# A change to a kernel

A Trainium2 kernel in raw Bass. Each change is traced through the code before it is run; then its result is given, and at the end why.

## The inputs

The reference program's inputs, by name, type and shape:

~~~text
L0_attn_x: float32 [4, 1024, 128]
L0_attn_w_qkv: float32 [384, 128]
L0_attn_b_qkv: float32 [384]
L0_attn_w_lepe: float32 [128, 1, 3]
L0_attn_b_lepe: float32 [128]
L0_ffn_g_shared: float32 [128]
L0_ffn_W1_s: float32 [2, 128, 512]
L0_ffn_b1_s: float32 [2, 512]
L0_ffn_W2_s: float32 [2, 512, 128]
L0_ffn_b2_s: float32 [2, 128]
L0_ffn_g_routed: float32 [128]
L0_ffn_W1_r: float32 [8, 128, 512]
L0_ffn_b1_r: float32 [8, 512]
L0_ffn_W2_r: float32 [8, 512, 128]
L0_ffn_b2_r: float32 [8, 128]
L0_ffn_centroids: float32 [128, 8]
~~~

## The kernel

This version passes the check below. Parts that the changes do not touch are left out, as marked.

~~~python
import concourse.bass as bass
from concourse import mybir
from contextlib import ExitStack
P = 128
C = 128
B, T = 4, 1024
NTOK = B * T
TILES = NTOK // P
BT = T // P
H, D = 16, 8
HG, J = 4, 4
GF = J * D
HID = 512
HT = HID // P
ES, ER = 2, 8
E = ES + ER
CH = 512
NCH = NTOK // CH
CT = CH // P
SCALE = float(D) ** -0.5
# ... lines 21 to 26 left out
AX = mybir.AxisListType
def wait_apart(eng, sem, value, passed):
    eng.wait_ge(sem, value)
    eng.sem_inc(passed, 1)
class Chain:
    def __init__(self, eng, sem, base=0, passed=None):
        self.eng, self.sem, self.base, self.n, self.passed = eng, sem, base, 0, passed
    def did(self, ins):
        ins.then_inc(self.sem, 1)
        self.n += 1
        return ins
    def settle(self, apart=False):
        self.eng.wait_ge(self.sem, self.base + self.n)
        if apart:
            self.eng.sem_inc(self.passed, 1)
def prologue(nc, keep, ffn, io, psum):
    QT = BT
    STEPS = 4
    with ExitStack() as ctx:
        def sb(name, shape, dt=F32):
            return ctx.enter_context(nc.sbuf_tensor(name, shape, dt))
        def sem(name):
            return ctx.enter_context(nc.semaphore(name))
# ... lines 50 to 82 left out
        passed = sem("p_passed")
# ... lines 84 to 90 left out
        own = sem("p_own")
# ... lines 92 to 101 left out
        xnT_out = sem("p_xnT_out")
        xrT_full = sem("p_xrT_full")
        xrT_out = sem("p_xrT_out")
# ... lines 105 to 114 left out
        def _(sp):
            x_v = io["x"].rearrange("b (t p) c -> b p t c", p=P)
            for i in range(2):
                sp.dma_start(x_q[i][:, :, :], x_v[i, :, :, :]).then_inc(x_in[i], 16)
                if i == 0:
                    sp.dma_start(ident[:, :], io["ident"]).then_inc(const_in, 16)
                    sp.dma_start(gains[:, :], io["gains"]).then_inc(const_in, 16)
                    sp.dma_start(cent[:, :], io["cent"]).then_inc(const_in, 16)
                    sp.dma_start(rank[:, :, :], io["rank"]).then_inc(const_in, 16)
            sp.dma_start(w1_in[0][:, :], io["w1"][:, 0, :]).then_inc(w1_ld[0], 16)
            sp.dma_start(w1_in[1][:, :], io["w1"][:, 1, :]).then_inc(w1_ld[1], 16)
            for i in range(2):
                sp.wait_ge(xn_ok, QT * (i + 1))
                sp.dma_start(x_q[i][:, :, :], x_v[2 + i, :, :, :]).then_inc(x_in[i], 16)
            with sp.Fori(1, E // 2) as pair:
                for i in range(2):
                    wait_apart(sp, w1_used, pair * 2 + i - 1, passed)
                    sp.dma_start(w1_in[i][:, :], io["w1"][:, bass.ds(pair * 2 + i, 1), :]
                                 .rearrange("p a n -> p (a n)")).then_inc(w1_ld[i], 16)
            sp.wait_ge(gateT_ok, 1)
            for h in range(2):
                sp.dma_start(io["gate_scratch"][h * P:(h + 1) * P, :], gateT[:, h, :]).then_inc(gateT_st, 16)
            sp.wait_ge(gateT_st, 32)
        @block.gpsimd
        def _(pool):
            for i in range(2):
                pool.dma_start(w2_in[i][:, :], io["w2"][:, i, :]).then_inc(w2_ld[i], 16)
            def split_pair(pair, more):
                for i in range(2):
# ... lines 144 to 146 left out
                    wait_apart(pool, w2_ld[i], 16 * (pair + 1), passed)
# ... lines 148 to 150 left out
                    if more:
                        wait_apart(pool, w2_used, e + 1, passed)
                        pool.dma_start(w2_in[i][:, :], io["w2"][:, bass.ds(e + 2, 1), :]
                                       .rearrange("p a n -> p (a n)")).then_inc(w2_ld[i], 16)
            with pool.Fori(0, E // 2 - 1) as pair:
                split_pair(pair, True)
# ... lines 157 to 162 stand in the diff
                    own_steps = Chain(dve, own, b * STEPS, passed)
                    dve.wait_ge(x_in[i], 16 * (pair + 1))
                    for t in range(QT):
                        last = nc.vector.bn_stats(st[:, t, :], x_q[i][:, t, :])
                    own_steps.did(last)
                    own_steps.settle(apart=True)
                    for t in range(QT):
                        last = nc.vector.bn_aggr(mv[:, t, :], st[:, t, :])
                    own_steps.did(last)
                    own_steps.settle()
# ... lines 173 to 190 left out
                    for h in range(2):
# ... lines 192 to 195 left out
                        nc.vector.tensor_tensor(ffn["xrl"][:, cols], tr_r[h][:, :],
                                                ffn["xrh"][:, cols].bitcast(F32), ALU.subtract).then_inc(xrT_out, 1)
# ... lines 198 to 219 left out
            for k in range(2):
                src = score if k == 0 else left
# ... lines 222 to 229 left out
                r.did(nc.vector.tensor_tensor(pick[k][:, :, :], hit[:, :, :], wide(best[:, :]), ALU.is_equal))
                r.settle()
                if k == 0:
                    r.did(nc.vector.scalar_tensor_tensor(left[:, :, :], pick[0][:, :, :], -4.0, score[:, :, :],
                                                         ALU.mult, ALU.add))
                    r.settle()
            r.did(nc.vector.tensor_tensor(pick[0][:, :, :], pick[0][:, :, :], pick[1][:, :, :], ALU.add))
            r.settle()
            r.did(nc.vector.tensor_tensor(gate[:, :, :], pick[0][:, :, :], score[:, :, :], ALU.mult))
            r.settle()
            nc.vector.tensor_tensor(gate[:, :, :], gate[:, :, :], wide(rtotal[:, :]), ALU.mult).then_inc(gate_ok, 1)
            dve.wait_ge(gateT_full, 2)
# ... lines 242 to 247 stand in the diff
                    act.wait_ge(var_ok, b + 1)
                    nc.scalar.activation(sd[:, :], var_eps[:, :], ACT.Sqrt).then_inc(sd_ok, 1)
# ... lines 250 to 255 left out
                    for h in range(2):
                        act.wait_ge(xnT_full, 2 * b + h + 1 + 4)
                        nc.scalar.activation(xnT[:, bass.ds(b * T + h * CH, CH)], tr_n[h][:, :],
                                             ACT.Copy).then_inc(xnT_out, 1)
            act.wait_ge(logit_ok, 1)
            nc.scalar.activation(th[:, :, :], logit[:, 0:TILES * ER].rearrange("p (t e) -> p t e", e=ER),
                                 ACT.Tanh, scale=0.5).then_inc(th_ok, 1)
        @block.tensor
        def _(pe):
            pe.wait_ge(const_in, 64)
            pe.sem_inc(xnT_full, 4)
            with pe.Fori(0, B // 2) as pair:
                for i in range(2):
# ... lines 269 to 287 stand in the diff
            last.then_inc(logit_ok, 1)
            pe.wait_ge(gate_ok, 1)
# ... lines 290 to 293 left out
def experts(nc, keep, ffn, io, psum):
    NQ = E * HT
    NY = 1 + ER
    LAG = 3
    HB = 4
    TAIL_AT, CONV_AT = 10, 22
    with ExitStack() as ctx:
        def sb(name, shape, dt=F32):
            return ctx.enter_context(nc.sbuf_tensor(name, shape, dt))
        def sem(name):
            return ctx.enter_context(nc.semaphore(name))
# ... lines 305 to 326 left out
        passed = sem("f_passed")
# ... lines 328 to 337 left out
        pool_own = sem("f_pool_own")
        tail_ok = sem("f_tail_ok")
        aux_full = sem("f_aux_full")
# ... lines 341 to 343 left out
        rest_st = sem("f_rest_st")
# ... lines 345 to 347 left out
        conv_ok = sem("f_conv_ok")
# ... lines 349 to 359 left out
        def _(sp):
            for dst, src in ((b1, "b1"), (b2, "b2"), (wv, "wv"), (cols, "cols")):
                sp.dma_start(dst[:, :], io[src]).then_inc(const_in, 16)
# ... lines 363 to 365 left out
            def load_x(c):
                sp.dma_start(x_c[:, :, :], x_v[bass.ds(c, 1), :, :, :].rearrange("a p t c -> p (a t) c"))\
                  .then_inc(x_c_in, 16)
            def store_rest(c):
                wait_apart(sp, rest_ok, c + 1, passed)
                sp.dma_start(rest_v[bass.ds(c, 1), :, :, :].rearrange("a p t c -> p (a t) c"), rest[:, :, :])\
                  .then_inc(rest_st, 16)
            def body(c, par, tail):
                for y in range(1, NY):
                    wait_apart(sp, y_out, c * NY + (y if y <= 2 else y + 1), passed)
                    src = gate_v[bass.ds(c, 1), y - 1, :, :]
                    sp.dma_start(gates[gate_slot(y)][:, :].rearrange("p (t n) -> p t n", n=P),
                                 src.broadcast_to([P, CT, P])).then_inc(gates_in[gate_slot(y)], 16)
# ... lines 379 to 391 stand in the diff
                toks = bass.ds(c * CH, CH)
                m = slice(ht * P, (ht + 1) * P)
                bank = hid_ps[q % HB]
                pe.wait_ge(gelu_ok, c * NQ + q + 1)
                nc.tensor.matmul(bank[:, :], ffn["w1h"][:, e, m], ffn["xrh"][:, toks], start=True, stop=False)
                nc.tensor.matmul(bank[:, :], ffn["w1h"][:, e, m], ffn["xrl"][:, toks], start=False, stop=False)
                nc.tensor.matmul(bank[:, :], ffn["w1l"][:, e, m], ffn["xrh"][:, toks], start=False, stop=True)\
                  .then_inc(hid_full, 1)
            def down(c, par, q):
                e, ht = q // HT, q % HT
                y = max(0, e - ES + 1)
                first, last = q in (0, *range(ES * HT, NQ, HT)), ht == HT - 1 and e >= ES - 1
                bank = y_ps[(par + y) % 2]
# ... lines 405 to 412 left out
            def tail_transposes(c):
                pe.wait_ge(tail_ok, c + 1)
                pe.wait_ge(v_ok, 2 * (c // 2) + 2)
                for bank, src in ((aux[0], silu_g), (aux[1], lepe_g)):
                    for t in range(CT):
                        last = nc.tensor.transpose(bank[:, t * P:(t + 1) * P], src[:, t * P:(t + 1) * P], ident[:, :])
                    last.then_inc(aux_full, 1)
            def v_product(b, after):
                pe.wait_ge(silu_out, after)
                pe.wait_ge(rest_ok, after)
# ... lines 423 to 436 left out
            tail_transposes(NCH - 1)
        @block.scalar
        def _(act):
            act.sem_inc(gelu_ok, HB)
            act.wait_ge(const_in, 64)
            def tanh_part(c, par):
# ... lines 443 to 449 stand in the diff
                for q in range(NQ):
                    act.wait_ge(hid_full, c * NQ + q + 1)
# ... lines 452 to 456 left out
                    if q == TAIL_AT + 1 and tail:
                        silu_part(c - 1)
# ... lines 459 to 465 stand in the diff
            tanh_part(NCH - 1, 1)
            silu_part(NCH - 1)
        @block.vector
# ... lines 469 to 474 stand in the diff
            nc.vector.tensor_tensor(b2s[:, :], b2[:, 0:1], b2[:, 1:2], ALU.add).then_inc(ready, 1)
            dve.wait_ge(ready, 2)
# ... lines 477 to 483 left out
            def output(c, par, y):
                dve.wait_ge(down_ok, c * NQ + (ES + y) * HT + HB)
                bank = y_ps[(par + y) % 2]
                if y == 0:
                    nc.vector.scalar_tensor_tensor(acc[par][:, :], bank[:, :], b2s[:, 0:1],
                                                   xnT[:, bass.ds(c * CH, CH)], ALU.add, ALU.add)\
# ... lines 490 to 493 left out
                if y > 2 or not (type(c) is int and c == 0):
                    dve.wait_ge(acc_ok, c * ER + y - 2)
# ... lines 496 to 504 stand in the diff
                dve.wait_ge(v_ok, 2 * b + 2)
                dve.wait_ge(tail_ok, tails)
# ... lines 507 to 512 left out
                nc.vector.scalar_tensor_tensor(lepe[:, :], v_pad[:, 2:T + 2], cols[:, 2:3], lepe[:, :],
                                               ALU.mult, ALU.add).then_inc(conv_ok, 1)
# ... lines 515 to 526 left out
            rest_part(NCH - 1)
        @block.gpsimd
        def _(pool):
# ... lines 530 to 534 left out
            def tail_part(c, par):
                wait_apart(pool, tanh_ok, c + 1, passed)
# ... lines 537 to 547 stand in the diff
                if tail:
# ... lines 549 to 552 left out
            tail_part(NCH - 1, 1)
def attention(nc, keep, io, psum):
    N = B * HG
    KT = T // P
# ... lines 557 to 570 stand in the diff
        def sem(name):
            return ctx.enter_context(nc.semaphore(name))
# ... lines 573 to 576 left out
        cosine = sb("cosine", [P, KT, D // 2])
        sine = sb("sine", [P, KT, D // 2])
        pre = sb("pre", [P, KT, W])
        expd = sb("expd", [P, KT, 2 * GF])
        feat = sb("feat", [P, KT, 2 * J, D])
        rope = [sb(f"rope{i}", [P, KT, 2 * J, D // 2]) for i in range(4)]
        turned = sb("turned", [P, KT, 2 * J, D])
        stage = [sb(f"stage{i}", [P, KT, 2 * J, ROWS], F32R) for i in range(2)]
        v_raw = [sb(f"v_raw{i}", [P, KT, J, D]) for i in range(2)]
        v_st = [sb(f"v_st{i}", [P, KT, J, ROWS]) for i in range(2)]
        k_raw = [sb(f"k_raw{i}", [P, T], F32R) for i in range(2)]
        q_raw = [sb(f"q_raw{i}", [P, T], F32R) for i in range(2)]
# ... lines 589 to 603 stand in the diff
        passed = sem("a_passed")
# ... lines 605 to 610 left out
        pool_own = sem("a_pool_own")
        front_ok = sem("a_front_ok")
        raw_ok = sem("a_raw_ok")
        qmask_in = [sem(f"a_qmask_in{i}") for i in range(2)]
        kmask_in = [sem(f"a_kmask_in{i}") for i in range(2)]
        max_full = sem("a_max_full")
        max_ok = sem("a_max_ok")
        shift_ok = sem("a_shift_ok")
        q_sh_ok = sem("a_q_sh_ok")
        v_st_ok = sem("a_v_st_ok")
        s_full = sem("a_s_full")
        exp_ok = sem("a_exp_ok")
        pv_ok = sem("a_pv_ok")
        pv_out = sem("a_pv_out")
        rsum_ok = sem("a_rsum_ok")
        attn_ok = sem("a_attn_ok")
        res_ok = sem("a_res_ok")
# ... lines 628 to 630 left out
        block = ctx.enter_context(nc.Block())
        def items(eng, body):
            for n in (-2, -1, 0):
                body(n, n % 2)
# ... lines 635 to 652 stand in the diff
            if f:
                out += [(AT_QKV[h], "qkv", h) for h in range(2)]
            if a:
                out += [(AT_SHIFT1, "shift", 1)]
            if a:
                out += [(SLOTS // 2 + 5, "out", 0)]
            if m:
# ... lines 660 to 667 stand in the diff
        @block.sync
        def _(sp):
            for dst, src in ((w_all, "wqkv"), (bias, "bqkv"), (cosine, "cosine"), (sine, "sine")):
                sp.dma_start(dst[:, :, :], io[src]).then_inc(const_in, 16)
            rest_v = io["rest_scratch"].rearrange("(b t p) (g f) -> p b g t f", p=P, t=KT, f=GF)
            out_v = io["out"].rearrange("b (h t p) (g f) -> p b g h t f", p=P, t=CT, f=GF)
            def body(n, par):
# ... lines 675 to 681 stand in the diff
                if m:
                    wait_apart(sp, raw_ok, 4 * (n + 2), passed)
                    if a:
                        sp.wait_ge(s_full, SLOTS * n)
# ... lines 686 to 705 stand in the diff
            items(sp, body)
            for h in range(2):
# ... lines 708 to 713 stand in the diff
            pool.wait_ge(const_in, 64)
            def front(f, par, base):
                own = Chain(pool, pool_own, base, passed)
                if not (type(f) is int and f < 2):
                    wait_apart(pool, pre_ok, 2 * (f - 1), passed)
                nc.gpsimd.tensor_copy(x_cur[par][:, :], xnT[:, bass.ds((f // HG) * T, T)]).then_inc(cur_ok, 1)
                nc.gpsimd.tensor_copy(w_cur[par][:, :], w_all[:, bass.ds(f % HG, 1), :]
                                      .rearrange("p a n -> p (a n)")).then_inc(cur_ok, 1)
                pool.wait_ge(exp_f_ok, f + 1)
                wait_apart(pool, pre_ok, 2 * (f + 1), passed)
                qk = pre[:, :, 0:2 * GF]
                flat = feat[:, :, :, :].rearrange("p t j d -> p t (j d)")
                own.did(nc.gpsimd.tensor_scalar(flat, qk, 0.0, None, ALU.max))
                own.did(nc.gpsimd.tensor_scalar(expd[:, :, :], expd[:, :, :], 1.0, None, ALU.min))
                nc.gpsimd.tensor_copy(v_raw[par][:, :, :, :].rearrange("p t j d -> p t (j d)"),
                                      pre[:, :, 2 * GF:W]).then_inc(front_ok, 1)
                own.settle()
                own.did(nc.gpsimd.tensor_tensor(flat, flat, expd[:, :, :], ALU.add))
                own.settle()
                cos_w = cosine[:, :, :].rearrange("p t (a d) -> p t a d", a=1).broadcast_to([P, KT, 2 * J, D // 2])
                sin_w = sine[:, :, :].rearrange("p t (a d) -> p t a d", a=1).broadcast_to([P, KT, 2 * J, D // 2])
                even, odd = feat[:, :, :, 0:D:2], feat[:, :, :, 1:D:2]
                for dst, src, table in ((0, even, cos_w), (1, odd, sin_w), (2, even, sin_w), (3, odd, cos_w)):
                    own.did(nc.gpsimd.tensor_tensor(rope[dst][:, :, :, :], src, table, ALU.mult))
                own.settle()
                own.did(nc.gpsimd.tensor_tensor(turned[:, :, :, 0:D:2], rope[0][:, :, :, :], rope[1][:, :, :, :],
                                                ALU.subtract))
                own.did(nc.gpsimd.tensor_tensor(turned[:, :, :, 1:D:2], rope[2][:, :, :, :], rope[3][:, :, :, :],
                                                ALU.add))
                own.settle(apart=True)
                if not (type(f) is int and f < 2):
                    wait_apart(pool, q_sh_ok, 2 * (f - 1), passed)
                st = stage[par]
                own.did(nc.gpsimd.tensor_copy(st[:, :, :, HI0:D].rearrange("p t j d -> p (t j) d"),
                                              turned[:, :, :, :].rearrange("p t j d -> p (t j) d")))
                own.did(nc.gpsimd.tensor_copy(st[:, :, 0:J, THIRD:THIRD + D], turned[:, :, 0:J, :]))
                own.did(nc.gpsimd.tensor_copy(st[:, :, J:2 * J, SECOND:SECOND + D], turned[:, :, J:2 * J, :]))
                own.settle()
                nc.gpsimd.tensor_tensor(st[:, :, 0:J, SECOND:SECOND + D], turned[:, :, 0:J, :],
                                        st[:, :, 0:J, HI0:D].bitcast(F32), ALU.subtract).then_inc(front_ok, 1)
                nc.gpsimd.tensor_tensor(st[:, :, J:2 * J, THIRD:THIRD + D], turned[:, :, J:2 * J, :],
                                        st[:, :, J:2 * J, HI0:D].bitcast(F32), ALU.subtract).then_inc(front_ok, 1)
# ... lines 756 to 764 stand in the diff
                own.did(nc.gpsimd.tensor_tensor(stage[par][:, ts, 0:J, SHIFT + 1:SHIFT + 2], src,
                                                hi.bitcast(F32), ALU.subtract))
                own.settle()
                pool.sem_inc(shift_ok, 1)
                assert own.n == POOL_MAX
            def values(m, par):
                if not (type(m) is int and m < 2):
                    pool.wait_ge(pv_ok, GROUPS * (m - 1) + 2)
                wait_apart(pool, front_ok, 3 * m + 1, passed)
                nc.gpsimd.tensor_copy(v_st[par][:, :, :, 0:D].rearrange("p t j d -> p (t j) d"),
                                      v_raw[par][:, :, :, :].rearrange("p t j d -> p (t j) d")).then_inc(v_st_ok, 1)
            def combine(n, par, h, base):
                own = Chain(pool, pool_own, base, passed)
                pool.wait_ge(attn_ok, 2 * n + h + 1)
                pool.wait_ge(rest_in[par], 16 * (n // 2 + 1))
                if not (type(n) is int and n == 0):
                    pool.wait_ge(res_st[h], 16 * n)
                a_v = attn[h][:, :, :, :].rearrange("p t j d -> p t (j d)")
                gate = silu_t[:, bass.ds((n // HG) * KT + h * CT, CT), bass.ds((n % HG) * GF, GF)]
                own.did(nc.gpsimd.tensor_tensor(result[h][:, :, :], a_v, gate, ALU.mult))
# ... lines 785 to 798 stand in the diff
                if f:
                    front(n + 2, par, base)
                    base = base + POOL_FRONT
                if m:
                    values(n + 1, 1 - par)
                if a:
                    combine(n, par, 0, base)
                    base = base + POOL_OUT
# ... lines 807 to 814 stand in the diff
            pe.wait_ge(ready, 5)
            pe.sem_inc(pv_ok, 2)
            def score(n, par, s):
                qh, kt, j = s // (KT * J), s // J % KT, s % J
                if s == 0:
                    pe.wait_ge(kmask_in[par], 16 * J * (n // 2 + 1))
# ... lines 821 to 827 stand in the diff
                if g == 0:
# ... lines 829 to 850 stand in the diff
                        pe.wait_ge(cur_ok, 2 * (n + 3))
                    if kind in "kq":
                        pe.wait_ge(front_ok, 3 * (n + 3))
# ... lines 854 to 860 stand in the diff
                        if kind == "qkv":
                            last = nc.tensor.matmul(bank[:, t * W:(t + 1) * W], x_cur[par][:, tile * P:(tile + 1) * P],
                                                    w_cur[par][:, :], start=True, stop=True)
                            continue
                        if kind == "out":
                            src = pv_sb[:, t * P:(t + 1) * P]
                        else:
                            st = stage[par if kind != "shift" or part == 1 else 1 - par]
                            heads = slice(J, 2 * J) if kind == "k" else slice(0, J)
                            src = st[:, tile, heads, :].rearrange("p j r -> p (j r)").bitcast(F32)
                        last = nc.tensor.transpose(bank[:, t * P:(t + 1) * P], src, ident[:, :])
# ... lines 872 to 897 stand in the diff
                    if kind == "qkv" and part == 1:
                        act.wait_ge(pre_ok, 2 * (n + 3))
                        nc.scalar.activation(expd[:, :, :], pre[:, :, 0:2 * GF], ACT.Exp).then_inc(exp_f_ok, 1)
                    if kind in ("k", "q", "shift"):
                        act.wait_ge(round_full, r + 1)
# ... lines 903 to 909 stand in the diff
                        nc.scalar.activation(dst[:, part * CH:(part + 1) * CH], bank[:, :], ACT.Copy)\
                          .then_inc(q_sh_ok if kind == "shift" else raw_ok, 1)
                        done = (2 * (n + (part == 0)) + part + 1) if kind == "shift" \
                            else 4 * (n + 2) + 2 * (kind == "q") + part + 1
                        act.wait_ge(q_sh_ok if kind == "shift" else raw_ok, done)
# ... lines 915 to 928 stand in the diff
                nc.vector.memset(stage[i][:, :, :, SHIFT:ROWS].bitcast(F32), 0.0).then_inc(ready, 1)
            nc.vector.memset(q_mask[0][:, :, :].bitcast(F32), 0.0)
            for i in range(2):
                nc.vector.memset(k_mask[i][:, :, :].bitcast(F32), 0.0)
            dve.wait_ge(ready, 3)
            for i in range(2):
# ... lines 935 to 944 stand in the diff
                    if kind == "qkv":
                        dve.wait_ge(round_full, r + 1)
                        f = n + 2
                        if part == 0 and not (type(n) is int and n < -1):
                            dve.wait_ge(front_ok, 3 * f)
                        wide = bias[:, bass.ds(f % HG, 1), :].broadcast_to([P, CT, W])
                        nc.vector.tensor_tensor(pre[:, part * CT:(part + 1) * CT, :],
                                                bank[:, 0:CT * W].rearrange("p (t w) -> p t w", w=W),
                                                wide, ALU.add).then_inc(pre_ok, 1)
                        dve.wait_ge(pre_ok, 2 * f + part + 1)
                        dve.sem_inc(round_free, 1)
                    if kind == "out":
# ... lines 957 to 980 stand in the diff
    with ExitStack() as ctx:
        keep = {
            "ident": ctx.enter_context(nc.sbuf_tensor("ident", [P, P], F32)),
            "xnT": ctx.enter_context(nc.sbuf_tensor("xnT", [P, NTOK], F32)),
            "silu_t": ctx.enter_context(nc.sbuf_tensor("silu_t", [P, TILES, C], F32)),
# ... lines 986 to 988 left out
        with ExitStack() as c2:
            psum = [c2.enter_context(nc.psum_tensor(f"ps{i}", [P, 512], F32)) for i in range(8)]
            ffn = {k: c2.enter_context(nc.sbuf_tensor(k, [P, NTOK], F32R)) for k in ("xrh", "xrl")}
            ffn |= {k: c2.enter_context(nc.sbuf_tensor(k, [P, E, HID], F32R)) for k in ("w1h", "w1l", "w2h", "w2l")}
# ... lines 993 to 1001 stand in the diff
    import concourse.bacc as bacc
# ... lines 1003 to 1042 left out
~~~

## The check

Each version is built for the chip and then run in the instruction-level simulator with its race detector on. The run must end, and the outputs must be finite and agree with the reference within bounds. A version can fail by a data race, a semaphore race, a deadlock, NaN or inf, wrong values, a read of memory that it has not written, or a refusal by the build. The simulator fills memory that was never written with NaN and refuses most reads of bytes that still belong to an earlier tile.

## Change 1, to the kernel above

~~~diff
--- before.py
+++ after.py
@@ -157,6 +157,7 @@
             split_pair(E // 2 - 1, False)
         @block.vector
         def _(dve):
+            dve.sem_inc(xrT_out, 2)
             with dve.Fori(0, B // 2) as pair:
                 for i in range(2):
                     b = pair * 2 + i
@@ -242,6 +243,7 @@
             nc.vector.tensor_copy(gateT[:, :, :].rearrange("p h n -> p (h n)"), tr_g[:, 0:2 * P]).then_inc(gateT_ok, 1)
         @block.scalar
         def _(act):
+            act.sem_inc(xnT_out, 2)
             with act.Fori(0, B // 2) as pair:
                 for i in range(2):
                     b = pair * 2 + i
@@ -269,19 +271,19 @@
                     b = pair * 2 + i
                     for h in range(2):
                         pe.wait_ge(xn_ok, QT * b + 4 * (h + 1))
-                        pe.wait_ge(xnT_out, 2 * b)
+                        pe.wait_ge(xnT_out, 2 * b + 2)
                         for k in range(4):
                             last = nc.tensor.transpose(tr_n[h][:, k * P:(k + 1) * P], xn_q[i][:, 4 * h + k, :],
                                                        ident[:, :])
                         last.then_inc(xnT_full, 1)
                     for h in range(2):
                         pe.wait_ge(xr_ok, QT * b + 4 * (h + 1))
-                        pe.wait_ge(xrT_out, 2 * b)
+                        pe.wait_ge(xrT_out, 2 * b + 2)
                         for k in range(4):
                             last = nc.tensor.transpose(tr_r[h][:, k * P:(k + 1) * P], xr_q[i][:, 4 * h + k, :],
                                                        ident[:, :])
                         last.then_inc(xrT_full, 1)
-            pe.wait_ge(xnT_out, 2 * B)
+            pe.wait_ge(xnT_out, 2 * B + 2)
             for t in range(TILES):
                 last = nc.tensor.matmul(logit[:, t * ER:(t + 1) * ER], xnT[:, t * P:(t + 1) * P], cent[:, :],
                                         start=True, stop=True)
@@ -379,13 +381,15 @@
                     if y == 4 and tail:
                         store_rest(c - 1)
                         load_x(c)
+            sp.sem_inc(rest_st, 16)
             load_x(0)
             chunks(sp, body)
             store_rest(NCH - 1)
-            sp.wait_ge(rest_st, 16 * NCH)
+            sp.wait_ge(rest_st, 16 * (NCH + 1))
         @block.tensor
         def _(pe):
             pe.sem_inc(down_ok, HB)
+            pe.sem_inc(aux_full, 2)
             pe.wait_ge(const_in, 64)
             def up(c, q):
                 e, ht = q // HT, q % HT
@@ -443,7 +447,7 @@
                 act.wait_ge(acc_ok, (c + 1) * ER)
                 nc.scalar.activation(tanh_g[:, :], acc[par][:, :], ACT.Tanh, scale=0.5).then_inc(tanh_ok, 1)
             def silu_part(c):
-                act.wait_ge(aux_full, 2 * c + 1)
+                act.wait_ge(aux_full, 2 * c + 1 + 2)
                 nc.scalar.activation(silu_t[:, bass.ds(c * CT, CT), :],
                                      aux[0][:, :].rearrange("p (t n) -> p t n", n=P), ACT.Copy).then_inc(silu_out, 1)
             def body(c, par, tail):
@@ -459,7 +463,7 @@
                     if q == CONV_AT + 1 and par == 0:
                         for h in range(2):
                             act.wait_ge(v_full, c + h + 1)
-                            act.wait_ge(conv_ok, c // 2)
+                            act.wait_ge(conv_ok, c // 2 + 1)
                             nc.scalar.activation(v_pad[:, 1 + h * CH:1 + (h + 1) * CH], aux[h][:, :],
                                                  ACT.Identity, bias=cols[:, 4:5]).then_inc(v_ok, 1)
             chunks(act, body)
@@ -469,6 +473,7 @@
         def _(dve):
             dve.sem_inc(split_ok, 2)
             dve.sem_inc(y_out, 2)
+            dve.sem_inc(conv_ok, 1)
             nc.vector.memset(v_pad[:, 0:1], 0.0)
             nc.vector.memset(v_pad[:, T + 1:T + 2], 0.0).then_inc(ready, 1)
             dve.wait_ge(const_in, 64)
@@ -496,9 +501,9 @@
                 nc.vector.scalar_tensor_tensor(gated[slot][:, :], bank[:, :], b2[:, ES + y - 1:ES + y],
                                                gates[slot][:, :], ALU.add, ALU.mult).then_inc(y_out, 1)
             def rest_part(c):
-                dve.wait_ge(aux_full, 2 * c + 2)
+                dve.wait_ge(aux_full, 2 * c + 2 + 2)
                 dve.wait_ge(x_c_in, 16 * (c + 1))
-                dve.wait_ge(rest_st, 16 * c)
+                dve.wait_ge(rest_st, 16 * (c + 1))
                 nc.vector.tensor_tensor(rest[:, :, :], aux[1][:, :].rearrange("p (t n) -> p t n", n=P),
                                         x_c[:, :, :], ALU.add).then_inc(rest_ok, 1)
             def convolve(b, tails):
@@ -537,11 +542,10 @@
                 own = Chain(pool, pool_own, 2 * c)
                 own.did(nc.gpsimd.tensor_scalar(tanh_g[:, :], tanh_g[:, :], 0.5, 0.5, ALU.mult, ALU.add))
                 own.settle()
-                if not (type(c) is int and c == 0):
-                    pool.wait_ge(aux_full, 2 * c)
+                pool.wait_ge(aux_full, 2 * c + 2)
                 own.did(nc.gpsimd.tensor_tensor(silu_g[:, :], acc[par][:, :], tanh_g[:, :], ALU.mult))
                 own.settle()
-                pool.wait_ge(conv_ok, c // 2 + 1)
+                pool.wait_ge(conv_ok, c // 2 + 2)
                 nc.gpsimd.tensor_tensor(lepe_g[:, :], lepe[:, par * CH:(par + 1) * CH], silu_g[:, :],
                                         ALU.mult).then_inc(tail_ok, 1)
             def body(c, par, tail):
@@ -557,14 +561,15 @@
     QH = T // CH
     SLOTS = QH * KT * J
     GROUPS = QH * KT
-    PAIRS = KT * J
+    HALVES = 2 * KT * J
+    SB, MB = 4, 2
     W = 3 * GF
     ROWS = 32
     HI0, SECOND, THIRD, SHIFT = 0, D, 2 * D, 3 * D
     FRONT_ROUNDS, ROUNDS = 6, 10
-    POOL_FRONT, POOL_MAX, POOL_OUT = 12, 2, 1
+    POOL_FRONT, POOL_MAX, POOL_OUT = 12, 3, 1
     POOL_STEPS = POOL_FRONT + QH * POOL_MAX + QH * POOL_OUT
-    AT_SHIFT1, AT_QKV, AT_K, AT_Q, AT_SHIFT0 = 12, (2, 5), (44, 47), (50, 53), 40
+    AT_SHIFT1, AT_QKV, AT_K, AT_Q, AT_SHIFT0, AT_LAST_OUT = 14, (3, 9), (44, 47), (50, 53), 40, 6
     with ExitStack() as ctx:
         def sb(name, shape, dt=F32):
             return ctx.enter_context(nc.sbuf_tensor(name, shape, dt))
@@ -589,15 +594,16 @@
         k_mask = [sb(f"k_mask{i}", [P, J, T], F32R) for i in range(2)]
         q_mask = [sb(f"q_mask{i}", [P, J, T], F32R) for i in range(2)]
         q_sh = [sb(f"q_sh{i}", [P, T], F32R) for i in range(2)]
-        neg_max = [sb(f"neg_max{i}", [P, KT, J, 1]) for i in range(2)]
+        neg_half = [sb(f"neg_half{i}", [P, KT, J, 2]) for i in range(2)]
+        neg_max = sb("neg_max", [P, CT, J, 1])
         prob = [sb(f"prob{i}", [P, J, CH]) for i in range(2)]
         pv_sb = sb("pv_sb", [P, CH])
         r_sum = sb("r_sum", [P, CT, J, 1])
         attn = [sb(f"attn{i}", [P, CT, J, D]) for i in range(2)]
         rest = [sb(f"rest_a{i}", [P, KT, GF]) for i in range(2)]
         result = [sb(f"result{i}", [P, CT, GF]) for i in range(2)]
-        s_ps = [psum[0], psum[1]]
-        m_ps = [psum["m0"], psum["m1"]]
+        s_ps = psum[0:SB]
+        m_ps = psum[SB:SB + MB]
         pv_ps = psum[6]
         bank = psum[7]
         const_in = sem("a_const_in")
@@ -635,18 +641,20 @@
             with eng.Fori(0, (N - 4) // 2) as pair:
                 body(pair * 2 + 1, 1)
                 body(pair * 2 + 2, 0)
-            for n in range(N - 3, N):
+            for n in range(N - 3, N + 1):
                 body(n, n % 2)
         def has(n):
             if type(n) is not int:
                 return True, True, True
-            return n >= 0, 0 <= n + 1 < N, n + 2 < N
+            return 0 <= n < N, 0 <= n + 1 < N, n + 2 < N
+        def after(n):
+            return type(n) is not int or 1 <= n <= N
         def rounds_before(n):
-            if type(n) is not int or 0 <= n <= N - 2:
-                return 2 * FRONT_ROUNDS + 1 + ROUNDS * n
-            if n < 0:
-                return FRONT_ROUNDS * (n + 2)
-            return rounds_before(N - 2) + ROUNDS - FRONT_ROUNDS
+            if type(n) is int and n < 1:
+                return sum(len(schedule(i)) for i in range(-2, n))
+            if type(n) is not int or n <= N - 2:
+                return rounds_before(0) + ROUNDS * n - 1
+            return rounds_before(n - 1) + len(schedule(n - 1))
         def schedule(n):
             a, m, f = has(n)
             out = []
@@ -660,8 +668,8 @@
                 out += [(AT_SHIFT0, "shift", 0)]
             if f:
                 out += [(AT_K[h], "k", h) for h in range(2)] + [(AT_Q[h], "q", h) for h in range(2)]
-            if a:
-                out += [(SLOTS, "out", 1)]
+            if after(n):
+                out += [(AT_LAST_OUT, "out", 1)]
             return [(*r, i) for i, r in enumerate(sorted(out, key=lambda r: r[0]))]
         def at(n, slot):
             return [(kind, part, rounds_before(n) + i) for s, kind, part, i in schedule(n) if s == slot]
@@ -675,7 +683,7 @@
                 a, m, f = has(n)
                 if a:
                     if not (type(n) is int and n < 2):
-                        wait_apart(sp, res_ok, 2 * (n - 1), passed)
+                        wait_apart(sp, res_ok, 2 * (n - 1) + 2, passed)
                     src = rest_v[:, bass.ds(n // HG, 1), bass.ds(n % HG, 1), :, :]
                     sp.dma_start(rest[par][:, :, :], src.rearrange("p b g t f -> p (b g t) f"))\
                       .then_inc(rest_in[par], 16)
@@ -686,20 +694,20 @@
                     for j in range(J):
                         sp.dma_start(k_mask[1 - par][j * ROWS:(j + 1) * ROWS, j, :].bitcast(F32),
                                      k_raw[1 - par][j * ROWS:(j + 1) * ROWS, :].bitcast(F32)).then_inc(kmask_in[1 - par], 16)
+                if after(n):
+                    store(n - 1, 1)
                 if a:
                     store(n, 0)
                 if f:
                     wait_apart(sp, raw_ok, 4 * (n + 3), passed)
                     if a:
-                        sp.wait_ge(max_full, PAIRS * (n + 1))
+                        sp.wait_ge(max_full, HALVES * (n + 1))
                     for j in range(J):
                         rows = slice(j * ROWS, j * ROWS + SHIFT)
                         sp.dma_start(q_mask[par][rows, j, :].bitcast(F32),
                                      q_raw[par][rows, :].bitcast(F32)).then_inc(qmask_in[par], 16)
-                if a:
-                    store(n, 1)
             def store(n, h):
-                wait_apart(sp, res_ok, 2 * n + h + 1, passed)
+                wait_apart(sp, res_ok, 2 * n + h + 1 + 2, passed)
                 dst = out_v[:, bass.ds(n // HG, 1), bass.ds(n % HG, 1), h, :, :]
                 sp.dma_start(dst.rearrange("p b g t f -> p (b g t) f"), result[h][:, :, :]).then_inc(res_st[h], 16)
             sp.wait_ge(ready, 5)
@@ -708,6 +716,7 @@
                 sp.wait_ge(res_st[h], 16 * N)
         @block.gpsimd
         def _(pool):
+            pool.sem_inc(res_ok, 2)
             for i in range(2):
                 nc.gpsimd.memset(v_st[i][:, :, :, D:ROWS], 0.0)
             nc.gpsimd.memset(q_mask[1][:, :, :].bitcast(F32), 0.0).then_inc(ready, 1)
@@ -756,9 +765,11 @@
                 assert own.n == POOL_FRONT
             def shift(m, par, h, base):
                 own = Chain(pool, pool_own, base, passed)
-                wait_apart(pool, max_ok, PAIRS * m + (h + 1) * PAIRS // 2 + 2, passed)
+                pool.wait_ge(max_ok, HALVES * m + (h + 1) * HALVES // 2 + MB)
                 ts = slice(h * CT, (h + 1) * CT)
-                src = neg_max[par][:, ts, :, :]
+                src = neg_max[:, :, :, :]
+                own.did(nc.gpsimd.tensor_tensor(src, neg_half[par][:, ts, :, 0:1], neg_half[par][:, ts, :, 1:2], ALU.min))
+                own.settle(apart=True)
                 hi = stage[par][:, ts, 0:J, SHIFT:SHIFT + 1]
                 own.did(nc.gpsimd.tensor_copy(hi, src))
                 own.settle()
@@ -785,14 +796,21 @@
                 own.settle()
                 nc.gpsimd.tensor_tensor(result[h][:, :, :], result[h][:, :, :],
                                         rest[par][:, h * CT:(h + 1) * CT, :], ALU.add).then_inc(res_ok, 1)
+            def steps_of(n):
+                a, m, f = has(n)
+                return POOL_OUT * (after(n) + a) + POOL_MAX * (a + m) + POOL_FRONT * f
+            def steps_before(n):
+                if type(n) is int and n < 1:
+                    return sum(steps_of(i) for i in range(-2, n))
+                if type(n) is not int or n <= N - 2:
+                    return steps_before(0) + POOL_STEPS * n - POOL_OUT
+                return steps_before(n - 1) + steps_of(n - 1)
             def body(n, par):
                 a, m, f = has(n)
-                if type(n) is not int or 0 <= n <= N - 2:
-                    base = 2 * POOL_FRONT + POOL_MAX + POOL_STEPS * n
-                elif n < 0:
-                    base = POOL_FRONT * (n + 2)
-                else:
-                    base = 2 * POOL_FRONT + POOL_MAX + POOL_STEPS * (N - 2) + POOL_STEPS - POOL_FRONT
+                base = steps_before(n)
+                if after(n):
+                    combine(n - 1, 1 - par, 1, base)
+                    base = base + POOL_OUT
                 if a:
                     shift(n, par, 1, base)
                     base = base + POOL_MAX
@@ -807,8 +825,6 @@
                 if m:
                     shift(n + 1, 1 - par, 0, base)
                     base = base + POOL_MAX
-                if a:
-                    combine(n, par, 1, base)
             items(pool, body)
         @block.tensor
         def _(pe):
@@ -821,7 +837,7 @@
                 if s in (0, SLOTS // 2):
                     pe.wait_ge(q_sh_ok, 2 * n + qh + 1)
                 pe.wait_ge(exp_ok, SLOTS * n + s + 1)
-                nc.tensor.matmul(s_ps[s % 2][:, :], k_mask[par][:, j, kt * P:(kt + 1) * P],
+                nc.tensor.matmul(s_ps[s % SB][:, :], k_mask[par][:, j, kt * P:(kt + 1) * P],
                                  q_sh[par][:, qh * CH:(qh + 1) * CH], start=True, stop=True).then_inc(s_full, 1)
             def weigh(n, par, g):
                 kt = g % KT
@@ -829,22 +845,19 @@
                     pe.wait_ge(v_st_ok, n + 1)
                 if kt == 0:
                     pe.wait_ge(pv_out, QH * n + g // KT + 1)
-                pe.wait_ge(exp_ok, SLOTS * n + J * (g + 1) + 2)
+                pe.wait_ge(exp_ok, SLOTS * n + J * (g + 1) + SB)
                 for j in range(J):
                     last = nc.tensor.matmul(pv_ps[j * ROWS:(j + 1) * ROWS, :], v_st[par][:, kt, j, :],
                                             prob[g % 2][:, j, :], start=kt == 0, stop=kt == KT - 1)
                 last.then_inc(pv_ok, 1)
             def maxima(m, par, k):
-                qt, j = k // J, k % J
+                qt, j, kh = k // 2 // J, k // 2 % J, k % 2
                 if k == 0:
                     pe.wait_ge(qmask_in[par], 16 * J * (m // 2 + 1))
                     pe.wait_ge(raw_ok, 4 * (m + 1))
-                pe.wait_ge(max_ok, PAIRS * m + k + 1)
-                for kh in range(2):
-                    last = nc.tensor.matmul(m_ps[k % 2][:, kh * CH:(kh + 1) * CH],
-                                            q_mask[par][:, j, qt * P:(qt + 1) * P],
-                                            k_raw[par][:, kh * CH:(kh + 1) * CH], start=True, stop=True)
-                last.then_inc(max_full, 1)
+                pe.wait_ge(max_ok, HALVES * m + k + 1)
+                nc.tensor.matmul(m_ps[k % MB][:, :], q_mask[par][:, j, qt * P:(qt + 1) * P],
+                                 k_raw[par][:, kh * CH:(kh + 1) * CH], start=True, stop=True).then_inc(max_full, 1)
             def rounds(n, par, slot):
                 for kind, part, r in at(n, slot):
                     if kind == "qkv":
@@ -854,7 +867,7 @@
                     if kind == "shift":
                         pe.wait_ge(shift_ok, 2 * (n + (part == 0)) + part + 1)
                     if kind == "out":
-                        pe.wait_ge(pv_out, QH * n + part + 1 + 1)
+                        pe.wait_ge(pv_out, QH * (n - part) + part + 1 + 1)
                     pe.wait_ge(round_free, r + 1)
                     for t in range(CT):
                         tile = part * CT + t
@@ -872,26 +885,26 @@
                     last.then_inc(round_full, 1)
             def body(n, par):
                 a, m, f = has(n)
-                for s in range(SLOTS + 1):
-                    if a and s < SLOTS:
+                for s in range(SLOTS):
+                    if a:
                         score(n, par, s)
-                    if m and s % 2 == 1:
-                        maxima(n + 1, 1 - par, s // 2)
+                    if m:
+                        maxima(n + 1, 1 - par, s)
                     if a and s % J == 1 and s > J:
                         weigh(n, par, s // J - 1)
-                    if a and s == SLOTS:
-                        weigh(n, par, GROUPS - 1)
+                    if s == 1 and after(n):
+                        weigh(n - 1, 1 - par, GROUPS - 1)
                     rounds(n, par, s)
             items(pe, body)
         @block.scalar
         def _(act):
-            act.sem_inc(exp_ok, 2)
+            act.sem_inc(exp_ok, SB)
             def soften(n, par, s):
                 qh, kt, j = s // (KT * J), s // J % KT, s % J
                 if j == 0:
                     act.wait_ge(pv_ok, GROUPS * n + s // J + 1)
                 act.wait_ge(s_full, SLOTS * n + s + 1)
-                nc.scalar.activation(prob[s // J % 2][:, j, :], s_ps[s % 2][:, :], ACT.Exp, scale=SCALE)\
+                nc.scalar.activation(prob[s // J % 2][:, j, :], s_ps[s % SB][:, :], ACT.Exp, scale=SCALE)\
                   .then_inc(exp_ok, 1)
             def rounds(n, par, slot):
                 for kind, part, r in at(n, slot):
@@ -903,7 +916,7 @@
                         other = kind == "shift" and part == 0
                         dst = {"k": k_raw, "q": q_raw, "shift": q_sh}[kind][1 - par if other else par]
                         if kind == "k" and has(n)[0]:
-                            act.wait_ge(max_full, PAIRS * (n + 1))
+                            act.wait_ge(max_full, HALVES * (n + 1))
                             act.wait_ge(kmask_in[par], 16 * J * (n // 2 + 1))
                         if kind == "q" and has(n)[0]:
                             act.wait_ge(qmask_in[par], 16 * J * (n // 2 + 1))
@@ -915,14 +928,14 @@
                         act.sem_inc(round_free, 1)
             def body(n, par):
                 a, m, f = has(n)
-                for s in range(SLOTS + 1):
-                    if a and s < SLOTS:
+                for s in range(SLOTS):
+                    if a:
                         soften(n, par, s)
                     rounds(n, par, s)
             items(act, body)
         @block.vector
         def _(dve):
-            dve.sem_inc(max_ok, 2)
+            dve.sem_inc(max_ok, MB)
             dve.sem_inc(round_free, 1)
             dve.sem_inc(pv_out, 1)
             for i in range(2):
@@ -935,10 +948,10 @@
                 nc.vector.memset(stage[i][:, :, J:2 * J, SHIFT:SHIFT + 2].bitcast(F32), 1.0)
                 nc.vector.memset(v_st[i][:, :, :, D:D + 1], 1.0).then_inc(ready, 1)
             def largest(m, par, k):
-                qt, j = k // J, k % J
-                dve.wait_ge(max_full, PAIRS * m + k + 1)
-                nc.vector.tensor_reduce(out=neg_max[par][:, qt, j, :], in_=m_ps[k % 2][:, :], axis=AX.X, op=ALU.max,
-                                        negate=True)\
+                qt, j, kh = k // 2 // J, k // 2 % J, k % 2
+                dve.wait_ge(max_full, HALVES * m + k + 1)
+                nc.vector.tensor_reduce(out=neg_half[par][:, qt, j, kh:kh + 1], in_=m_ps[k % MB][:, :], axis=AX.X,
+                                        op=ALU.max, negate=True)\
                    .then_inc(max_ok, 1)
             def rounds(n, par, slot):
                 for kind, part, r in at(n, slot):
@@ -957,24 +970,26 @@
                         dve.wait_ge(round_full, r + 1)
                         v = bank[:, :].rearrange("p (t j r) -> p t j r", t=CT, r=ROWS)
                         nc.vector.reciprocal(r_sum[:, :, :, :], v[:, :, :, D:D + 1]).then_inc(rsum_ok, 1)
-                        dve.wait_ge(rsum_ok, 2 * n + part + 1)
-                        if not (type(n) is int and n == 0):
-                            dve.wait_ge(res_ok, 2 * n)
+                        item = n - part
+                        dve.wait_ge(rsum_ok, 2 * item + part + 1)
+                        dve.wait_ge(res_ok, 2 * (item - 1) + part + 1 + 2)
                         nc.vector.tensor_tensor(attn[part][:, :, :, :], v[:, :, :, 0:D],
                                                 r_sum[:, :, :, :].broadcast_to([P, CT, J, D]),
                                                 ALU.mult).then_inc(attn_ok, 1)
-                        dve.wait_ge(attn_ok, 2 * n + part + 1)
+                        dve.wait_ge(attn_ok, 2 * item + part + 1)
                         dve.sem_inc(round_free, 1)
             def take_values(n, h):
                 dve.wait_ge(pv_ok, GROUPS * n + (h + 1) * KT + 2)
                 nc.vector.tensor_copy(pv_sb[:, :], pv_ps[:, :]).then_inc(pv_out, 1)
             def body(n, par):
                 a, m, f = has(n)
-                for s in range(SLOTS + 1):
-                    if m and s % 2 == 1:
-                        largest(n + 1, 1 - par, s // 2)
-                    if a and s in (SLOTS // 2 + 2, SLOTS):
-                        take_values(n, s // SLOTS)
+                for s in range(SLOTS):
+                    if m:
+                        largest(n + 1, 1 - par, s)
+                    if a and s == SLOTS // 2 + 2:
+                        take_values(n, 0)
+                    if s == 2 and after(n):
+                        take_values(n - 1, 1)
                     rounds(n, par, s)
             items(dve, body)
 def build(nc, io):
@@ -993,9 +1008,7 @@
             prologue(nc, keep, ffn, io, psum)
             experts(nc, keep, ffn, io, psum)
         with ExitStack() as c3:
-            def bank(name, n=1):
-                return c3.enter_context(nc.psum_tensor(name, [P, 512 * n], F32))
-            psum = {0: bank("s0"), 1: bank("s1"), "m0": bank("m0", 2), "m1": bank("m1", 2), 6: bank("pv"), 7: bank("sh")}
+            psum = [c3.enter_context(nc.psum_tensor(f"pa{i}", [P, 512], F32)) for i in range(8)]
             attention(nc, keep, io, psum)
 def kernel(**inputs):
     import numpy as np
~~~

### Trace

1. The hunks in order.
   - Prologue: `xrT_out` and `xnT_out` start at 2, and the PE waits rise by 2.
   - Experts: `rest_st` starts at 16, `aux_full` at 2, `conv_ok` at 1. Their waits in SP, ACT, DVE and Pool rise to match, and one guarded wait becomes unconditional.
   - Constants: `HALVES` = 64, `SB` = 4, `MB` = 2, `POOL_MAX` = 3, `AT_SHIFT1` = 14, `AT_QKV` = (3, 9), `AT_LAST_OUT` = 6.
   - Buffers: `neg_half[2]` and one `neg_max`; `s_ps` = banks 0-3, `m_ps` = banks 4-5, `pv_ps` = 6, `bank` = 7.
   - Items now run to n = 16; `has`, `after` and `rounds_before` change, and "out" 1 moves to the next item's body.
   - SP: store order and `res_ok` values. Pool: seed of `res_ok`, a min step in `shift`, `steps_before`, and `combine(n - 1, 1 - par, 1, base)` at the head of the body.
   - PE, ACT, DVE: half maxima every slot, `weigh` of group 15 at the next s = 1, `take_values(n - 1, 1)` at s = 2, shifted "out" waits.
   - Build: eight one-bank PSUM tensors.

2. Prologue seeds. At b = 0 PE waits `xnT_out` >= 2, which the ACT seed meets. At b = 1 it waits for 4, the seed plus two copies. At b = 3 it waits for 8, which is 2 + 6. The end wait is 2B + 2 = 10, which is 2 + 8. `xrT_out` has the same arithmetic on DVE. Each seed comes from the engine that makes the later increments, so nothing is lost.

3. Experts seeds. `aux_full`: `silu_part(0)` waits for 3, `rest_part(0)` for 4, `tail_part(0)` for 2, which are the old values plus 2. `conv_ok`: `tail_part(0)` waits for 2, the seed plus the first convolution; the ACT wait at c = 0 is 1, the seed. `rest_st`: could the SP increment and a DMA's increments both meet a wait? `rest_part(0)` waits for 16. The first store waits for `rest_ok` >= 1, which DVE makes after that wait, so only the seed can meet it. The Trainium skill's DMA page advises a dedicated semaphore that is 0 at its first DMA use, and this one stands at 16. That is a caution left open; values stay multiples of 16 and the last wait, 16 * 9, is reachable.

4. Score banks. With the seed of 4, `score` s waits `exp_ok` >= 64n + s + 1, so soften s - 4 is done, the last reader of bank s % 4. `weigh` g waits for 64n + 4(g + 1) + 4, all four probabilities of the group. `maxima` k waits `max_ok` >= 64m + k + 1 with seed 2, so `largest` k - 2 has released bank k % 2. These close.

5. Are `neg_half` and `neg_max` reused too early? `neg_max` is written and read only on Pool, with `settle` after the write and after both readers. DVE writes `neg_half[1 - par]` for item n + 1 in body n; the last reader is `shift(n - 1, ..., 1)` in Pool body n - 1. Maxima n + 1 wait `raw_ok` 4(n + 2), which needs the k and q rounds of body n - 1, which need `front_ok` 3(n + 2), made by Pool after that shift settled. Ordered.

6. Counts. N = 16. `steps_of(-2)` = 12 and `steps_of(-1)` = 3 + 12 = 15, so base(0) = 27. Body 0 makes 1 + 6 + 12 = 19, and the formula gives base(1) = 27 + 20 - 1 = 46, which agrees. base(14) = 306, base(15) = 314, base(16) = 319. Rounds: 6 + 7 = 13 before n = 0, 9 in body 0, giving 22; the formula gives 13 + 10 - 1 = 22. The last bodies have 4, 3 and 1 rounds. All agree.

7. Late weighing. `values(n + 1)` overwrites `v_st[1 - par]` after `pv_ok` >= 16n + 2, meaning all 16n groups including group 15 of n - 1. `take_values(n - 1, 1)` waits for the same number. `weigh(n, par, 0)` at s = 5 waits `pv_out` >= 2n + 1, which the copy at DVE s = 2 supplies. `pv_sb` is rewritten at s = 34, after DVE's round at slot 6 has waited `round_full`. No fault here.

8. Moved output. Can Pool reach its new first action without something PE makes later? Body 1 is the first with `after(n)` true. Pool begins with `combine(0, 0, 1, base)`, since `combine(n - 1, 1 - par, 1, base)` stands above `shift` and `front`. It executes `pool.wait_ge(attn_ok, 2 * n + h + 1)` with n = 0, h = 1: `attn_ok` >= 2. Body 0 holds only the "out" 0 round, so `attn_ok` is 1. The second increment is DVE's "out" 1 round of body 1, placed at `AT_LAST_OUT` = 6.

9. What must PE do before slot 6 of body 1? Sorted, `schedule(1)` is qkv 0 at 3, out 1 at 6, qkv 1 at 9, shift 1 at 14, and so on. At slot 3 PE runs `pe.wait_ge(cur_ok, 2 * (n + 3))`, that is `cur_ok` >= 8. Each `front` increments `cur_ok` twice. Fronts 0, 1 and 2 ran in Pool bodies -2, -1 and 0, so the value is 6. The next two come from `front(3)`, which Pool calls after `combine` in body 1.

10. Could another path break this? PE is one stream, and its wait at slot 3 blocks the transposes at slot 6. DVE's out round needs that `round_full`, so `attn_ok` cannot become 2. Pool is held at its own wait, and the `tensor_copy` instructions for `x_cur` and `w_cur` stand behind it. `cur_ok` has no other incrementer in the printed lines. The ring is PE on `cur_ok` 8, Pool on `attn_ok` 2, DVE on PE's round. It does not depend on timing. In the old order, `combine(n, par, 1, base)` closed the body, behind `front`, and "out" 1 ran at the end of the same item, so no such ring existed.

11. Remaining places. SP's stores wait `res_ok` 2n + h + 3, the right count over seed 2. DVE's wait on `res_ok` before writing `attn[part]` is 2(item - 1) + part + 3, the matching combine of the item before. PSUM totals eight banks, and the min operands are all SBUF on Pool, so they are legal. SBUF growth is about 320 bytes per partition.

12. Weighing: the ring in body 1 is certain on every schedule. The `rest_st` seed is only a caution and its waits are ordered. The forecast is that the first two phases complete and attention stops at item 1, with PE, Pool and DVE waiting on each other.

Verdict before the run: it deadlocks (chance of passing: 3 in 100).

### Result

The version was refused by the build.

~~~text
AssertionError: tensor_tensor on nc.gpsimd: min with in0 dt.float32, in1 dt.float32 and out dt.float32 has no Pool-engine datapath: with a floating-point out the Pool engine runs only pow, or add, subtract and mult on floating-point inputs (neuron-cc: NCC_IBIR766 "the Pool engine only supports pow/add/subtract/mult for float TensorTensor", or NCC_IXCG966 / NCC_IXCG083 when in0 is a 32- or 64-bit integer); use nc.vector.tensor_tensor
  line 828, in _: items(pool, body)
  line 640, in items: body(n, n % 2)
  line 826, in body: shift(n + 1, 1 - par, 0, base)
  line 771, in shift: own.did(nc.gpsimd.tensor_tensor(src, neg_half[par][:, ts, :, 0:1], neg_half[par][:, ts, :, 1:2], ALU.min))
~~~

## Trying a fix

The message refuses `min` in a Pool `tensor_tensor` with fp32 inputs and output. It comes from the step that the change added to `shift`, which joins both halves of `neg_half` into `neg_max`; step 11 called that legal. The printed Pool code already uses `ALU.min` in `tensor_scalar`, and the message permits add and subtract. A repair can form the minimum from these: subtract, clamp the difference at 0.0, add back. That makes five counted steps, so `POOL_MAX` becomes 5. This place keeps the join on Pool and needs no new semaphore. The build stopped before the ring of steps 8 to 10 could run: `cur_ok` 8 at PE slot 3 stands before the round at slot 6 that Pool's first action needs. `AT_LAST_OUT` = 2 puts that round first.

~~~diff
--- before.py
+++ after.py
@@ -568,7 +568,7 @@
     HI0, SECOND, THIRD, SHIFT = 0, D, 2 * D, 3 * D
     FRONT_ROUNDS, ROUNDS = 6, 10
-    POOL_FRONT, POOL_MAX, POOL_OUT = 12, 3, 1
+    POOL_FRONT, POOL_MAX, POOL_OUT = 12, 5, 1
     POOL_STEPS = POOL_FRONT + QH * POOL_MAX + QH * POOL_OUT
-    AT_SHIFT1, AT_QKV, AT_K, AT_Q, AT_SHIFT0, AT_LAST_OUT = 14, (3, 9), (44, 47), (50, 53), 40, 6
+    AT_SHIFT1, AT_QKV, AT_K, AT_Q, AT_SHIFT0, AT_LAST_OUT = 14, (3, 9), (44, 47), (50, 53), 40, 2
     with ExitStack() as ctx:
         def sb(name, shape, dt=F32):
@@ -769,5 +769,10 @@
                 ts = slice(h * CT, (h + 1) * CT)
                 src = neg_max[:, :, :, :]
-                own.did(nc.gpsimd.tensor_tensor(src, neg_half[par][:, ts, :, 0:1], neg_half[par][:, ts, :, 1:2], ALU.min))
+                own.did(nc.gpsimd.tensor_tensor(src, neg_half[par][:, ts, :, 0:1], neg_half[par][:, ts, :, 1:2],
+                                                ALU.subtract))
+                own.settle(apart=True)
+                own.did(nc.gpsimd.tensor_scalar(src, src, 0.0, None, ALU.min))
+                own.settle()
+                own.did(nc.gpsimd.tensor_tensor(src, src, neg_half[par][:, ts, :, 1:2], ALU.add))
                 own.settle(apart=True)
                 hi = stage[par][:, ts, 0:J, SHIFT:SHIFT + 1]
~~~

Every new Pool form is one that the kernel already uses or the message permits. With `POOL_MAX` 5, base(0) is 29, body 0 makes 23 steps, and 29 + 24 - 1 is 52, so the counts agree. Rounding moves the shift slightly, which the row sum cancels. At slot 2, PE has issued the late `weigh`, and DVE copies before its round, so Pool can reach `front`. The risks are the seeded `rest_st` and left-out lines never yet run. Chance of passing: 77 in 100.

The patched version passed the check.

The run bears out both mends together: the build accepts `shift`, and the run ends within the bounds. The patch cures both faults for the check and keeps the join on Pool. It gives up an exact minimum, since subtract and add round, two counted steps more per `shift`, and the later slot of the "out" 1 round. The subtract, clamp and add form is one possible repair, not a forced one: the message itself names `nc.vector.tensor_tensor`. The left-out lines are the same as in the kernel that passed, so they had run there; what had not yet run was this version as a whole. Neither the new `AT_LAST_OUT` nor the ring was run alone, and the patched version was not run on a chip.

## Why change 1 failed

The rule that decides the case comes from the message: a Pool `tensor_tensor` with a floating-point out is limited by its ALU operation, wherever its operands lie. The Trainium skill's page "GPSIMD Engine Reference" sends elementwise add, mul and max to VectorE as the faster engine; that is advice on speed and does not show that the build accepts an operation on Pool. Before the change `shift` only copied and subtracted, because `largest` reduced both halves at once on DVE.

A second rule covers the ring of steps 8 to 10, which no run has shown: where one engine's first action of a body waits for a round, nothing that the engines making that round do before it may wait for that first engine's later actions. The old order kept `combine(n, par, 1, base)` behind `front`.

On a chip. The build refuses this version, so no program exists and nothing reaches a chip.

The trace in hindsight. Step 11 went wrong: "the min operands are all SBUF on Pool, so they are legal". It checked the memory and assumed the operation. Every printed Pool `tensor_tensor` of the passing kernel uses `ALU.add`, `ALU.subtract` or `ALU.mult`; its `ALU.max` and `ALU.min` stand in `tensor_scalar`. The new line was thus the first of its kind, which called for a check of opcode and dtype.

Step 12 ranked a run-time ring first, though a refusal by the build precedes any run. The ring of steps 8 to 10 holds on recount, but it was never run: the build stopped first, and the patched version does not have it, since its "out" 1 round at slot 2 stands before the PE's `cur_ok` wait at slot 3. The `rest_st` seed, the caution of step 3, stayed in place in the patched version, which passed.

To carry over. When a change adds a Pool `tensor_tensor`, check its ALU operation together with the dtypes, not only that its operands lie in SBUF: the build refuses min on float32 there, and it does so before any deadlock in the same version can show.
